# Two-layer graph network with normalisation, feed-forward and routed experts

A Trainium2 kernel in raw Bass, and a series of changes to it. Each change is traced through the code, then its result is given.

The kernel hand-schedules five engine programs that share SBUF buffers through views and are ordered only by named semaphores. For each of the five column blocks of the adjacency matrix, the vector engine builds source and target one-hots in the four-slot rings `S` and `D` inside `H`, and `count_block` on the tensor engine multiplies them into PSUM to count edges. `s_onehot` tells the tensor engine that a slot is filled, and `s_used`, started at `RING`, tells the writer that the slot was consumed a group earlier. The scalar engine takes square roots of degrees and copies transposed chunks out of PSUM while `scale_block` writes the scaled adjacency to `C`. Later stages reuse `H`, `XT`, `FB` and `G` for the feed-forward, three graph layers, routing, and a loop over expert tiles whose rows pass through DRAM.

## The inputs

The reference program's inputs, by name, type and shape:

~~~text
x: float32 [625, 512]
src: int32 [20000]
dst: int32 [20000]
L0_gnn_W_conv: float32 [512, 128]
L0_gnn_b_conv: float32 [128]
L0_gnn_W_lin: float32 [128, 512]
L0_gnn_b_lin: float32 [512]
L0_ffn_Wa: float32 [3, 160, 160]
L0_ffn_ba: float32 [3, 160]
L0_ffn_Ws: float32 [3, 160, 160]
L0_ffn_bs: float32 [3, 160]
L1_gnn_W: float32 [3, 512, 512]
L1_gnn_b: float32 [3, 512]
L1_ffn_Wr: float32 [15, 512]
L1_ffn_br: float32 [15]
L1_ffn_W1: float32 [16, 512, 2048]
L1_ffn_b1: float32 [16, 2048]
L1_ffn_W2: float32 [16, 2048, 512]
L1_ffn_b2: float32 [16, 512]
~~~

## The kernel

This version passes the check below. Parts that the changes do not touch are left out, as marked.

~~~python
from contextlib import ExitStack
import numpy as np
import concourse.bass as bass
from concourse import mybir
F32 = mybir.dt.float32
BF16 = mybir.dt.bfloat16
F16 = mybir.dt.float16
I32 = mybir.dt.int32
U32 = mybir.dt.uint32
ALU = mybir.AluOpType
ACT = mybir.ActivationFunctionType
AX = mybir.AxisListType
N_NODES, DIM, N_EDGES = 625, 512, 20000
NCH = 5
NC = N_NODES // NCH
KD = DIM // 128
HALF = (N_NODES + 1) // 2
NPAD = 2 * HALF
HALVES = ((0, HALF), (HALF, N_NODES))
EPS = 1e-5
RING = 4
GROUP = RING * NC
EG = N_EDGES // GROUP
DW = NC + 1
GE = 160
GM, GT = 128, GE - 128
CASES = 4
NT = CASES + 1
NF = 5
RESULT = 100
NE, HID = 16, 2048
MH = HID // 128
SA, SB_ = 64, 32
SLOTS = SA + SB_
MORE = (N_NODES - 1) // SLOTS
MAX_PAIRS = NE // 2 + -(-MORE // 2)
TAB = 2 * MAX_PAIRS
ROUND = 12582912.0
def build(nc, x, src, dst, Wconv, bconv, Wlin, blin, Wa, ba, Ws, bs, Wg, bg, Wr, br, W1, b1, W2, b2, out):
    ctx = ExitStack()
    with ctx:
        ctx.enter_context(nc.allow_non_contiguous_dma(reason="small bias columns"))
        def sb(name, shape, dt=F32):
            return ctx.enter_context(nc.sbuf_tensor(name, shape, dt))
        def sem(name):
            return ctx.enter_context(nc.semaphore(name))
# ... lines 47 to 50 left out
        XT = sb("XT", [128, 4 * NPAD])
        H = sb("H", [128, NCH * DIM])
        FB = sb("FB", [128, 4 * NPAD])
        C = sb("C", [128, NCH, NPAD])
        G = sb("G", [128, KD * DIM])
# ... lines 56 to 58 left out
        tri16 = sb("tri16", [128, 128], BF16)
        iota_i = XT[:, 1792:1792 + NPAD].bitcast(I32)
        rev_i = H[:, 1504:1504 + NCH * 64].bitcast(I32)
        iota = sb("iota", [128, NPAD], F16)
        rev = sb("rev", [128, NCH, 64], F16)
        stats = sb("stats", [128, NCH, 6])
        mv = sb("mv", [128, NCH, 2])
        rstd = sb("rstd", [128, NCH])
        bconv_c = sb("bconv_c", [128, 1])
        bg_c = sb("bg_c", [128, 2, KD])
        bf_c = sb("bf_c", [128, NT])
        b3_c = sb("b3_c", [2 * CASES, 1])
        br_b = sb("br_b", [128, 15])
        wr_T = sb("wr_T", [128, KD, 15])
        dis_c = sb("dis_c", [128, NCH])
        w3_T = sb("w3_T", [128, NT, 2 * CASES])
        feat = sb("feat", [128, NCH, NF, 2])
        small = sb("small", [128, 728])
        gidx = sb("gidx", [128, NCH], U32)
        ranges = sb("ranges", [1, 3, NCH], I32)
        tab = sb("tab", [1, TAB], I32)
        npairs_t = sb("npairs_t", [1, 1], I32)
        thr_i = sb("thr_i", [128, 16], I32)
        thr = sb("thr", [128, 16])
        lidx = sb("lidx", [128, NCH], U32)
        P = ctx.enter_context(nc.psum_tensor("P", [128, 8, 512], F32))
        assert RING * HALF + RING * DW // 2 <= 1504
        S = H[:, 0:RING * HALF].bitcast(BF16).rearrange("p (r n) -> p r n", r=RING)
        D = H[:, RING * HALF:RING * HALF + RING * DW // 2].bitcast(BF16).rearrange("p (r n) -> p r n", r=RING)
        loops = G[:, 0:NCH * NC].bitcast(BF16)
        ident16 = loops[0:NC, GROUP:GROUP + NC]
        wconv = H[:, 1880:1880 + DIM].rearrange("p (k n) -> p k n", k=KD)
        h0 = FB[:, 1764:1764 + NCH * 128].rearrange("p (c n) -> p c n", c=NCH)
        ei = FB[0:EG, 0:2 * GROUP].bitcast(I32).rearrange("p (s e) -> p s e", s=2)
        er = FB[0:EG, 2 * GROUP:4 * GROUP].rearrange("p (s e) -> p s e", s=2)
        ew = 2 * EG - 1
        ef = small[:, 0:2 * RING * ew].rearrange("p (s j g) -> p s j g", s=2, j=RING)
        blin_b = H[:, 640:640 + DIM]
        dis_r = FB[:, 0:NPAD]
        XTn = XT[:, :].rearrange("p (k n) -> p k n", k=KD)
        FBn = FB[:, :].rearrange("p (k n) -> p k n", k=KD)
        Hn = H[:, :].rearrange("p (c n) -> p c n", c=NCH)
        Gw = G[:, :].rearrange("p (k n) -> p k n", k=KD)
        wlin = XT[:, 0:DIM]
        wnat = XT[:, 640:640 + 5 * 128].rearrange("p (b n) -> p b n", b=5)
        wmid = sb("wmid", [128, 5, 128])
        win = G[:, 1024:1024 + 4 * GE].rearrange("p (c o) -> p c o", c=CASES)
        win_tail = G[:, 1024 + CASES * GE:1024 + CASES * (GE + GT)].rearrange("p (c o) -> p c o", c=CASES)
        fT = G[:, 0:N_NODES]
        y3T = H[0:2 * CASES, 2 * N_NODES:3 * N_NODES]
        agg0 = H[:, 0:N_NODES]
        def ffn_features(layer, t):
            if t < CASES:
                return (FB if layer else XT)[:, t * N_NODES:(t + 1) * N_NODES]
            return H[:, layer * N_NODES:(layer + 1) * N_NODES]
        def ffn_group(g):
            layer, h, t = g // (2 * NT), g // NT % 2, g % NT
            return (layer, t) + HALVES[h]
        bg2_b = FB[:, 0:DIM]
        wr_nat = XT[0:15, 1280:1280 + DIM]
        h_sb = H[:, 0:3 * DIM].rearrange("p (t n) -> p t n", t=3)
        xT = [H[:, 1536 + b * KD * SLOTS:1536 + (b + 1) * KD * SLOTS].rearrange("p (k s) -> p k s", k=KD) for b in range(2)]
        hT = FB[:, 0:MH * SLOTS].rearrange("p (m s) -> p m s", m=MH)
        xr = [XT[0:SLOTS, b * DIM:(b + 1) * DIM] for b in range(2)]
        y_sb = [XT[:, 1024 + b * 384:1024 + (b + 1) * 384] for b in range(2)]
        b1_nat = G[:, 0:256].rearrange("p (h n) -> p h n", h=2)
        b1T = G[:, 256:512]
        bT = [G[:, 512 + b * MH:512 + (b + 1) * MH] for b in range(2)]
        b2g = C[0:NC, :, 0:DIM]
        x_dram = nc.dram_tensor("x_rows", [(TAB + 1) * SLOTS, DIM], F32, kind="Internal").ap()
        y_dram = nc.dram_tensor("y_rows", [TAB * SLOTS, DIM], F32, kind="Internal").ap()
        def sv(at, *dims):
            n = int(np.prod(dims))
            v = small[:, at:at + n]
            names = " ".join(f"d{i}" for i in range(len(dims)))
            if len(dims) > 1:
                v = v.rearrange(f"p ({names}) -> p {names}", **{f"d{i}": d for i, d in enumerate(dims)})
            return v
        leaf = sv(150, NCH, NE)
        oh16 = small[:, 230:230 + NCH * NE // 2].bitcast(BF16).rearrange("p (c e) -> p c e", e=NE)
        s_edges, s_x, s_wconv, s_blin, s_cols = (sem(n) for n in ("edges_in", "x_in", "wconv_in", "blin_in", "cols_in"))
        s_wlin, s_ffnw, s_win, s_gw, s_bg2 = (sem(n) for n in ("wlin_in", "ffnw_in", "win_in", "gnnw_in", "bg2_in"))
        s_w1 = [sem(f"w1_in{b}") for b in range(2)]
        s_w2 = [[sem(f"w2_in{b}_{q}") for q in range(4)] for b in range(2)]
        s_xr = [sem(f"tile_rows_in{b}") for b in range(2)]
        s_iota, s_ident, s_rev, s_ones, s_loops, s_winz, s_xb = (sem(n) for n in
            ("iota_ready", "ident_ready", "rev_ready", "ones_ready", "loops_ready", "win_cleared", "x_plus_blin"))
        s_pool = sem("pool_chain")
        s_zero, s_yz = sem("zeros_ready"), sem("zeros_stored")
        s_dve = sem("dve_chain")
        s_var, s_std, s_ln = sem("var_ready"), sem("std_ready"), sem("layernorm_ready")
        s_tp, s_tpc = sem("transposed"), sem("transposed_copied")
        s_h0, s_h0c = sem("h0_ready"), sem("h0_copied")
        s_onehot, s_used = sem("onehot_ready"), sem("onehot_used")
        s_er, s_mm, s_ecol, s_mmrow, s_range = (sem(n) for n in ("edge_floats", "group_min_max", "edge_columns", "min_max_rows", "ranges_ready"))
        s_blk, s_h0s = sem("block_counted"), sem("h0_scaled")
        s_sq, s_dis, s_disc, s_A = (sem(n) for n in ("sqrt_degree_ready", "dis_ready", "dis_col", "adjacency_ready"))
        s_dcp = sem("dis_col_product")
        s_agg0, s_agg0c, s_lin, s_x1 = sem("agg0_ready"), sem("agg0_copied"), sem("lin_ready"), sem("x1_ready")
        s_feat, s_fT, s_fTc, s_wmid, s_wmidc = (sem(n) for n in ("feat_ready", "featT", "featT_copied", "wmid_T", "wmid_copied"))
        s_fm, s_fd, s_fa, s_y3 = sem("ffn_mm"), sem("ffn_dve_copied"), sem("ffn_act_copied"), sem("ffn_out_ready")
        s_y3c, s_wint = sem("ffn_out_copied"), sem("win_tail_copied")
        s_xsum = sem("x1_plus_norm")
        s_gh, s_ghc, s_ga, s_gac, s_x3 = (sem(n) for n in ("gnn_h", "gnn_h_copied", "gnn_agg", "gnn_agg_copied", "x3_ready"))
        s_wrT, s_wrTc, s_lg, s_oh, s_rank, s_table = (sem(n) for n in ("wr_T", "wr_T_copied", "logits", "onehot16", "ranks", "table_ready"))
        s_scat, s_b2g, s_b1, s_b1T, s_b1Tc, s_x3b = (sem(n) for n in
            ("rows_scattered", "b2_gathered", "b1_in", "b1_transposed", "b1_copied", "x3_plus_b2"))
        s_xT, s_xTc = sem("tile_transposed"), sem("tile_copied")
        s_h, s_hc, s_hT, s_gelu, s_l2 = (sem(n) for n in ("hidden_bank", "hidden_copied", "hidden_transposed", "gelu_done", "expert_out"))
        s_bTc, s_ycp, s_w1u = sem("tile_bias_copied"), sem("y_copied"), sem("w1_rows_used")
        s_yst = [sem(f"y_stored{b}") for b in range(2)]
        s_gat, s_fin, s_out, s_stored = [sem(f"y_gathered{c}") for c in range(NCH)], sem("final_ready"), sem("out_stored"), sem("all_tiles_stored")
        block = ctx.enter_context(nc.Block())
        def rows16(n):
            return ((0, n // 16 * 16), (n // 16 * 16, n))
        n_zero, n_ffnw = [0], [0]
        @block.sync
        def _(sp):
            for i, e in enumerate((src, dst)):
                sp.dma_start(ei[:, i, :], e.rearrange("(g e) -> g e", e=GROUP)).then_inc(s_edges, 16)
# ... lines 179 to 182 left out
            sp.wait_ge(s_zero, 1)
            blk = SLOTS * NCH
            for rows, first in ((x_dram, 0), (y_dram, NE * SLOTS)):
                for at in range(first, rows.shape[0], blk):
                    k = min(blk, rows.shape[0] - at) // SLOTS
                    sp.dma_start(rows[at:at + k * SLOTS, :].rearrange("(p c) n -> p c n", p=SLOTS), xn[0:SLOTS, 0:k, :]).then_inc(s_yz, 16)
                    n_zero[0] += 16
            sp.dma_start(bconv_c[:, :], bconv.rearrange("(p a) -> p a", a=1)).then_inc(s_cols, 16)
# ... lines 191 to 239 left out
            def load_rows(b, i):
                sp.dma_start(xr[b], x_dram[bass.ds(i * SLOTS, SLOTS), :]).then_inc(s_xr[b], 16)
            sp.wait_ge(s_scat, 16 * NCH)
            load_rows(0, 0)
# ... lines 244 to 247 left out
            with sp.Fori(0, pairs - 1) as p:
                for b in range(2):
                    done = 2 * p + b + 1
                    e = sp.value_load(tab[0:1, bass.ds(done + 1, 1)], min_val=0, max_val=NE - 1)
                    for k in range(KD):
                        if k < KD - 1:
                            sp.wait_ge(s_w1u, (done - 1) * (KD - 1) + k + 1)
                        else:
                            sp.wait_ge(s_h, done * 3)
                        sp.dma_start(w1_sb[b][:, k, :], W1[bass.ds(e, 1), k * 128:(k + 1) * 128, :].rearrange("a p n -> (a p) n")).then_inc(s_w1[b], 16)
                    sp.wait_ge(s_xT, done + 1)
                    load_rows(1 - b, done + 2)
                    for q in range(4):
                        sp.wait_ge(s_l2, 4 * (done - 1) + q + 1)
                        sp.dma_start(w2_sb[b][:, 4 * q:4 * q + 4, :],
                                     W2[bass.ds(e, 1), q * DIM:(q + 1) * DIM, :].rearrange("a (m p) n -> p (a m) n", p=128)).then_inc(s_w2[b][q], 16)
            for c in range(NCH):
                sp.wait_ge(s_fin, c + 1)
# ... lines 266 to 269 left out
        def _(pool):
            n = [0]
            def link(ins):
                n[0] += 1
                ins.then_inc(s_pool, 1)
                pool.wait_ge(s_pool, n[0])
            nc.gpsimd.iota(iota_i[:, :], pattern=[[1, NPAD]], base=0, channel_multiplier=0).then_inc(s_iota, 1)
            nc.gpsimd.iota(rev_i, pattern=[[0, NCH * 4], [-1, 16]], base=16, channel_multiplier=0).then_inc(s_rev, 1)
            nc.gpsimd.memset(wnat[:, 4, :], 0.0)
            nc.gpsimd.memset(w3_T[:, :, :], 0.0)
            nc.gpsimd.memset(xn[:, :, :], 0.0).then_inc(s_zero, 1)
            link(nc.gpsimd.memset(ident[:, :], 0.0))
            nc.gpsimd.affine_select(out=ident[:, :], in_=ident[:, :], compare_op=ALU.not_equal, fill=1.0, base=0,
                                    pattern=[[-1, 128]], channel_multiplier=1).then_inc(s_ident, 1)
            nc.gpsimd.iota(thr_i[:, :], pattern=[[SLOTS, 16]], base=SLOTS, channel_multiplier=0).then_inc(s_iota, 1)
            nc.gpsimd.memset(ones[:, :], 1.0).then_inc(s_ones, 1)
            link(nc.gpsimd.memset(ones16[:, :], 1.0))
            nc.gpsimd.affine_select(out=tri16[:, :], in_=ones16[:, :], compare_op=ALU.is_gt, fill=0.0, base=0,
                                    pattern=[[1, 128]], channel_multiplier=-1).then_inc(s_ones, 1)
            link(nc.gpsimd.memset(loops[:, :], 0.0))
            nc.gpsimd.affine_select(out=ident16, in_=ident16, compare_op=ALU.not_equal, fill=1.0, base=0,
# ... lines 291 to 299 left out
            for c in range(NCH):
                nc.gpsimd.indirect_dma_start(out=x_dram[:, :], out_offset=bass.IndirectOffsetOnAxis(ap=gidx[0:NC, c:c + 1], axis=0),
                                             in_=xn[0:NC, c, :], in_offset=None).then_inc(s_scat, 16)
            for c in range(NCH):
                nc.gpsimd.indirect_dma_start(out=b2g[:, c, :], out_offset=None, in_=b2,
                                             in_offset=bass.IndirectOffsetOnAxis(ap=lidx[0:NC, c:c + 1], axis=0)).then_inc(s_b2g, 16)
            pool.wait_ge(s_b2g, 16 * NCH)
            nc.gpsimd.tensor_tensor(xs[0:NC, :, :], xs[0:NC, :, :], b2g, ALU.add).then_inc(s_x3b, 1)
            pairs = pool.value_load(npairs_t[0:1, 0:1], min_val=NE // 2, max_val=MAX_PAIRS)
            for b in range(2):
                pool.wait_ge(s_yst[b], 96 * pairs + 96)
            pool.sem_inc(s_stored, 1)
            pool.wait_ge(s_stored, 1)
            for c in range(NCH):
                nc.gpsimd.indirect_dma_start(out=xn[0:NC, c, :], out_offset=None, in_=y_dram[:, :],
                                             in_offset=bass.IndirectOffsetOnAxis(ap=gidx[0:NC, c:c + 1], axis=0)).then_inc(s_gat[c], 16)
            for c in range(NCH):
                pool.wait_ge(s_gat[c], 16)
        @block.scalar
        def _(act):
            ln_no = [0]
            def sqrt_var():
                ln_no[0] += 1
                act.wait_ge(s_var, ln_no[0])
                nc.scalar.activation(rstd[0:NC, :], rstd[0:NC, :], ACT.Sqrt).then_inc(s_std, 1)
            tp_no = [0]
            def copy_chunk(c, bank):
                tp_no[0] += 1
                act.wait_ge(s_tp, tp_no[0])
                nc.scalar.activation(XTn[:, :, c * NC:(c + 1) * NC], P[:, bank, 0:KD * NC].rearrange("p (k n) -> p k n", k=KD),
                                     ACT.Copy).then_inc(s_tpc, 1)
            def copy_transposed():
                for c in range(NCH):
                    copy_chunk(c, c)
            sqrt_var()
            for t in range(NCH):
                act.wait_ge(s_blk, t + 1)
                nc.scalar.activation(dis_r[0:NC, t * NC:(t + 1) * NC], P[0:NC, 2 * (t % 3) + 1, NC:2 * NC], ACT.Sqrt).then_inc(s_sq, 1)
                if t == 0:
                    act.wait_ge(s_wmid, 1)
                    nc.scalar.activation(wmid[:, 0:4, :], P[:, 6, :].rearrange("p (b n) -> p b n", b=4), ACT.Copy).then_inc(s_wmidc, 1)
                    nc.scalar.activation(wmid[:, 4, :], P[:, 7, 128:256], ACT.Copy).then_inc(s_wmidc, 1)
                    nc.scalar.activation(wr_T[:, :, :], P[:, 7, 0:KD * 15].rearrange("p (k o) -> p k o", k=KD), ACT.Copy).then_inc(s_wmidc, 1)
                else:
                    copy_chunk(t - 1, 6)
            copy_chunk(4, 0)
            act.wait_ge(s_h0, 1)
            nc.scalar.activation(h0[0:NC, 0:4, :], P[0:NC, 7, :].rearrange("p (c n) -> p c n", c=4), ACT.Copy).then_inc(s_h0c, 1)
            act.wait_ge(s_h0, 2)
            nc.scalar.activation(h0[0:NC, 4, :], P[0:NC, 1, 0:128], ACT.Copy).then_inc(s_h0c, 1)
            act.wait_ge(s_cols, 16 * 4)
            for i, (a, b) in enumerate(HALVES):
                act.wait_ge(s_agg0, i + 1)
                nc.scalar.activation(agg0[:, a:b], P[:, 2 + i, 0:b - a], ACT.Identity, bias=bconv_c[:, 0:1]).then_inc(s_agg0c, 1)
            sqrt_var()
            act.wait_ge(s_ffnw, n_ffnw[0])
            for g in range(1, 4 * NT, 2):
                layer, t, a, b = ffn_group(g)
                act.wait_ge(s_fm, g + 1)
                nc.scalar.activation(ffn_features(layer, t)[:, a:b], P[:, g % 8, 0:b - a], ACT.Relu,
                                     bias=(bf_c[:, t:t + 1] if layer else 0.0)).then_inc(s_fa, 1)
            act.wait_ge(s_y3, 2)
            nc.scalar.activation(y3T[:, HALF:N_NODES], P[0:2 * CASES, 5, 0:N_NODES - HALF], ACT.Identity, bias=b3_c[:, 0:1]).then_inc(s_y3c, 1)
            sqrt_var()
            copy_transposed()
            for l in range(2):
                for g in range(2 * KD):
                    m, (a, b) = g // 2, HALVES[g % 2]
                    act.wait_ge(s_ga, l * (2 * KD) + g + 1)
                    nc.scalar.activation(XTn[:, m, a:b], P[:, (5 + g) % 8, 0:b - a], ACT.Relu,
                                         bias=bg_c[:, l, m:m + 1]).then_inc(s_gac, 1)
            sqrt_var()
            copy_transposed()
            act.sem_inc(s_ycp, 1)
            for b in range(2):
                act.sem_inc(s_yst[b], 96)
            act.wait_ge(s_table, 1)
            pairs = act.value_load(npairs_t[0:1, 0:1], min_val=NE // 2, max_val=MAX_PAIRS)
            with act.Fori(0, pairs) as p:
                for b in range(2):
                    i = 2 * p + b
                    act.wait_ge(s_bTc, i + 1)
                    for rd in range(2):
                        act.wait_ge(s_hT, 3 * i + rd + 1)
                        for c in range(8):
                            m = 8 * rd + c
                            g = nc.scalar.activation(hT[:, m, 0:SA], P[:, 3 + rd, c * SA:(c + 1) * SA], ACT.Gelu, bias=bT[b][:, m:m + 1])
                            if c % 4 == 3:
                                g.then_inc(s_gelu, 1)
                    act.wait_ge(s_hT, 3 * i + 3)
                    for m in range(MH):
                        g = nc.scalar.activation(hT[:, m, SA:SLOTS], P[:, 0, m * SB_:(m + 1) * SB_], ACT.Gelu, bias=bT[b][:, m:m + 1])
                        if m % 4 == 3:
                            g.then_inc(s_gelu, 1)
                    act.wait_ge(s_l2, 4 * i + 4)
                    act.wait_ge(s_yst[b], 96 * p + 96)
                    nc.scalar.activation(y_sb[b][:, 256:384], P[:, 5, 0:128], ACT.Copy)
                    nc.scalar.activation(y_sb[b][:, 0:256], P[:, 7, 0:256], ACT.Copy).then_inc(s_ycp, 1)
                    act.wait_ge(s_ycp, i + 2)
                    for g in range(2):
                        act.dma_start(y_dram[bass.ds(i * SLOTS, SA), g * 256:(g + 1) * 256], y_sb[b][g * SA:(g + 1) * SA, 0:256]).then_inc(s_yst[b], 16)
                    for g in range(4):
                        act.dma_start(y_dram[bass.ds(i * SLOTS + SA, SB_), g * 128:(g + 1) * 128], y_sb[b][g * SB_:(g + 1) * SB_, 256:384]).then_inc(s_yst[b], 16)
        @block.tensor
        def _(pe):
            pe.wait_ge(s_ident, 1)
            pe.wait_ge(s_er, 1)
            for i in range(2):
                for j in range(RING):
                    at = (i * RING + j) * EG
                    t = nc.tensor.transpose(P[0:NC, 6, at:at + EG], er[:, i, j * NC:(j + 1) * NC], ident[0:EG, 0:EG])
            t.then_inc(s_ecol, 1)
            pe.wait_ge(s_mm, 1)
            for i in range(2):
                mm = nc.tensor.matmul(P[0:1, 7, i * EG:(i + 1) * EG], stats[0:EG, 0, i:i + 1], ident[0:EG, 0:EG], start=True, stop=True)
            mm.then_inc(s_mmrow, 1)
            pe.wait_ge(s_ones, 2)
            pe.wait_ge(s_loops, 1)
            pe.wait_ge(s_range, 1)
            def count_block(t):
                b0 = 2 * (t % 3)
                odd = t % 2
                if t >= 3:
                    pe.wait_ge(s_A, t - 2)
                length = pe.value_load(ranges[0:1, 1, t:t + 1], min_val=1, max_val=EG)
                base = pe.value_load(ranges[0:1, 2, t:t + 1], min_val=0, max_val=NCH * EG)
                nc.tensor.matmul(P[0:NC, b0, 0:4 * NC], ident16, loops[0:NC, 0:4 * NC], start=True, stop=False, skip_group_check=True)
                nc.tensor.matmul(P[0:NC, b0 + 1, 0:2 * NC], ident16, loops[0:NC, 0:2 * NC], start=True, stop=False, skip_group_check=True)
                with pe.Fori(0, length) as u:
                    for j in range(RING):
                        pe.wait_ge(s_onehot, (base + u) * RING + j + 1)
                        hot = D[0:NC, j, odd:odd + NC]
                        for m in range(NCH):
                            nc.tensor.matmul(P[0:NC, b0 + m // 4, (m % 4) * NC:(m % 4 + 1) * NC], S[0:NC, j, m * NC:(m + 1) * NC], hot,
                                             start=False, stop=False, skip_group_check=True)
                        nc.tensor.matmul(P[0:NC, b0 + 1, NC:2 * NC], ones16[0:NC, 0:NC], hot,
                                         start=False, stop=False, skip_group_check=True).then_inc(s_used, 1)
                nc.tensor.matmul(P[0:NC, b0 + 1, NC:2 * NC], ones16[0:NC, 0:NC], ident16, start=False, stop=False, skip_group_check=True)
                w = GROUP - t * NC
                nc.tensor.matmul(P[0:NC, b0, 0:4 * NC], ident16, loops[0:NC, w:w + 4 * NC], start=False, stop=True, skip_group_check=True)
                nc.tensor.matmul(P[0:NC, b0 + 1, 0:2 * NC], ident16, loops[0:NC, w + 4 * NC:w + 6 * NC],
                                 start=False, stop=True, skip_group_check=True).then_inc(s_blk, 1)
            def transpose_chunk(c, bank):
                for k in range(KD):
                    t = nc.tensor.transpose(P[:, bank, k * NC:(k + 1) * NC], xn[0:NC, c, k * 128:(k + 1) * 128], ident[0:NC, 0:NC])
                t.then_inc(s_tp, 1)
            def conv_chunk(c, bank, at):
                pe.wait_ge(s_tpc, c + 1)
                for k in range(KD):
                    mm = nc.tensor.matmul(P[0:NC, bank, at:at + 128], XTn[:, k, c * NC:(c + 1) * NC],
                                          wconv[:, k, :], start=(k == 0), stop=(k == KD - 1))
                if c >= 3:
                    mm.then_inc(s_h0, 1)
            count_block(0)
            pe.wait_ge(s_ffnw, n_ffnw[0])
            pe.wait_ge(s_range, 1)
            for k in range(5):
                bank, at = (6, k * 128) if k < 4 else (7, 128)
# ... lines 458 to 475 left out
            def transpose_norm():
                ln_no[0] += 1
                pe.wait_ge(s_ln, ln_no[0])
                for c in range(NCH):
                    transpose_chunk(c, c)
# ... lines 481 to 541 left out
            def gnn_h(l):
                pe.wait_ge(s_gw, 16 * (l + 1))
                for c in range(NCH):
                    for k in range(KD):
                        mm = nc.tensor.matmul(P[0:NC, c, :], XTn[:, k, c * NC:(c + 1) * NC], Gw[:, k, :], start=(k == 0), stop=(k == KD - 1))
                    mm.then_inc(s_gh, 1)
# ... lines 548 to 585 left out
            def transpose_rows(use, b):
                pe.wait_ge(s_xr[b], 16 * use)
                for k in range(KD):
                    t = nc.tensor.transpose(P[:, 6, k * SLOTS:(k + 1) * SLOTS], xr[b][:, k * 128:(k + 1) * 128], ident[0:SLOTS, 0:SLOTS])
                t.then_inc(s_xT, 1)
# ... lines 591 to 618 left out
                    def second_a(q):
                        pe.wait_ge(s_w2[b][q], 16 * (p + 1))
                        pe.wait_ge(s_gelu, 8 * i + q + 1)
                        for m in range(4 * q, 4 * q + 4):
                            for g in range(2):
                                nc.tensor.matmul(P[g * SA:(g + 1) * SA, 7, 0:256], hT[:, m, 0:SA], w2_sb[b][:, m, g * 256:(g + 1) * 256],
                                                 start=(m == 0), stop=(m == MH - 1))
                    def second_b(q):
                        pe.wait_ge(s_gelu, 8 * i + 4 + q + 1)
                        for m in range(4 * q, 4 * q + 4):
                            for g in range(4):
                                mm = nc.tensor.matmul(P[g * SB_:(g + 1) * SB_, 5, 0:128], hT[:, m, SA:SLOTS], w2_sb[b][:, m, g * 128:(g + 1) * 128],
                                                      start=(m == 0), stop=(m == MH - 1))
                        mm.then_inc(s_l2, 1)
# ... lines 633 to 645 left out
        def _(dve):
            n = [0]
            def link(ins):
                n[0] += 1
                ins.then_inc(s_dve, 1)
                dve.wait_ge(s_dve, n[0])
# ... lines 652 to 655 left out
            nc.vector.tensor_reduce(stats[0:EG, 0, 0:1], er[:, 1, :], AX.X, ALU.min)
            nc.vector.tensor_reduce(stats[0:EG, 0, 1:2], er[:, 1, :], AX.X, ALU.max).then_inc(s_mm, 1)
            dve.wait_ge(s_iota, 2)
            nc.vector.tensor_copy(thr[:, :], thr_i[:, :])
# ... lines 660 to 664 left out
            lo, hi, cnt, cum5 = (small[0:1, 640 + 5 * i:645 + 5 * i] for i in range(4))
            first = iota[0:1, 0:NCH * NC].rearrange("p (t n) -> p t n", n=NC)[:, :, 0:1].to_broadcast([1, NCH, EG])
            ts(up, iota[0:1, 0:EG], 1.0, None, ALU.add)
            ts(down, iota[0:1, 0:EG], -1.0, float(EG), ALU.mult, ALU.add)
            dve.wait_ge(s_ecol, 1)
            nc.vector.tensor_copy(ef[0:NC, :, :, 0:EG], P[0:NC, 6, 0:2 * RING * EG].rearrange("p (s j g) -> p s j g", s=2, j=RING))
            dve.wait_ge(s_mmrow, 1)
            link(tt(dif, P[0:1, 7, EG:2 * EG].unsqueeze(1).to_broadcast([1, NCH, EG]), first, ALU.subtract))
            link(ts(occ, dif, 0.0, None, ALU.is_ge))
            link(tt(dif, P[0:1, 7, 0:EG].unsqueeze(1).to_broadcast([1, NCH, EG]), first, ALU.subtract))
            link(stt(occ, dif, float(NC), occ, ALU.is_lt, ALU.mult))
            link(tt(dif, occ, down.unsqueeze(1).to_broadcast([1, NCH, EG]), ALU.mult))
            link(tt(occ, occ, up.unsqueeze(1).to_broadcast([1, NCH, EG]), ALU.mult))
            nc.vector.tensor_reduce(lo, dif, AX.X, ALU.max)
            link(nc.vector.tensor_reduce(hi, occ, AX.X, ALU.max))
            link(ts(lo, lo, -1.0, float(EG), ALU.mult, ALU.add))
            link(ts(lo, lo, float(EG - 1), None, ALU.min))
            link(tt(cnt, hi, lo, ALU.subtract))
            link(ts(cnt, cnt, 1.0, None, ALU.max))
            dve.wait_ge(s_ones, 2)
            link(nc.vector.tensor_tensor_scan(cum5, ones[0:1, 0:NCH], cnt, 0.0, ALU.mult, ALU.add))
            nc.vector.tensor_copy(ranges[0:1, 0, :], lo)
            nc.vector.tensor_copy(ranges[0:1, 1, :], cnt)
            tt(ranges[0:1, 2, :], cum5, cnt, ALU.subtract).then_inc(s_range, 1)
            dve.wait_ge(s_range, 1)
            dve.sem_inc(s_used, RING)
            def onehots(t):
                lo_g = dve.value_load(ranges[0:1, 0, t:t + 1], min_val=0, max_val=EG - 1)
                length = dve.value_load(ranges[0:1, 1, t:t + 1], min_val=1, max_val=EG)
                base = dve.value_load(ranges[0:1, 2, t:t + 1], min_val=0, max_val=NCH * EG)
                even = t * NC - t % 2
                with dve.Fori(0, length) as u:
                    for j in range(RING):
                        dve.wait_ge(s_used, (base + u) * RING + j + 1)
                        ts(S[0:NC, j, :], iota[0:NC, :], ef[0:NC, 0, j, bass.ds(lo_g + u, 1)], None, ALU.is_equal)
                        ts(D[0:NC, j, :], iota[0:NC, even:even + DW], ef[0:NC, 1, j, bass.ds(lo_g + u, 1)], None,
                           ALU.is_equal).then_inc(s_onehot, 1)
            def scale_block(t):
                cols = slice(t * NC, (t + 1) * NC)
                row = dis_r[0:NC, cols]
                dve.wait_ge(s_sq, t + 1)
                nc.vector.reciprocal(row, row).then_inc(s_dis, 1)
                dve.wait_ge(s_dis, t + 1)
                b0 = 2 * (t % 3)
                tt(C[0:NC, 0:4, cols], P[0:NC, b0, 0:4 * NC].rearrange("p (m n) -> p m n", m=4),
                   row.unsqueeze(1).to_broadcast([NC, 4, NC]), ALU.mult)
                tt(C[0:NC, 4, cols], P[0:NC, b0 + 1, 0:NC], row, ALU.mult).then_inc(s_A, 1)
            ln_no = [0]
            def norm(chunk_ready=None):
                for c in range(NCH):
                    if chunk_ready:
                        chunk_ready(c)
                    last = nc.vector.bn_stats(stats[0:NC, c, :], xs[0:NC, c, :])
                link(last)
                for c in range(NCH):
                    last = nc.vector.bn_aggr(mv[0:NC, c, :], stats[0:NC, c, :])
                link(last)
                ts(rstd[0:NC, :], mv[0:NC, :, 1], EPS, None, ALU.add).then_inc(s_var, 1)
                ln_no[0] += 1
                dve.wait_ge(s_std, ln_no[0])
# ... lines 725 to 742 left out
            def x1_chunk(c):
                dve.wait_ge(s_lin, c + 1)
                tt(xs[0:NC, c, :], xs[0:NC, c, :], P[0:NC, c, :], ALU.add).then_inc(s_x1, 1)
                dve.wait_ge(s_x1, c + 1)
# ... lines 747 to 775 left out
            dve.wait_ge(s_y3, 1)
            ts(y3T[:, 0:HALF], P[0:2 * CASES, 4, 0:HALF], b3_c[:, 0:1], None, ALU.add).then_inc(s_y3c, 1)
            dve.wait_ge(s_y3, 3)
            y3 = P[0:NC, 6, 0:2 * CASES * NCH].rearrange("p (c n) -> p c n", c=NCH)
# ... lines 780 to 795 left out
            with dve.Fori(0, 3) as l:
                for c in range(NCH):
                    dve.wait_ge(s_gh, l * NCH + c + 1)
                    ts(Hn[0:NC, c, :], P[0:NC, c, :], dis_c[0:NC, c:c + 1], None, ALU.mult).then_inc(s_ghc, 1)
            dve.wait_ge(s_bg2, 16)
            def x3_chunk(c):
                dve.wait_ge(s_ga, 4 * KD + c + 1)
                link(tt(xn[0:NC, c, :], P[0:NC, (5 + c) % 8, :], bg2_b[0:NC, :], ALU.add))
                stt(xs[0:NC, c, :], xn[0:NC, c, :], 0.0, xs[0:NC, c, :], ALU.max, ALU.add).then_inc(s_x3, 1)
                dve.wait_ge(s_x3, c + 1)
# ... lines 806 to 834 left out
            def picked(to, values):
                link(tt(pick[0:NC], leaf[0:NC], values, ALU.mult))
                link(nc.vector.tensor_reduce(to[0:NC, :], pick[0:NC], AX.X, ALU.add))
# ... lines 838 to 851 left out
            link(nc.vector.tensor_reduce(more[0:1, 4:5], more[0:1, 0:4], AX.X, ALU.add))
            ts(npairs_t[0:1, :], more[0:1, 4:5], float(NE // 2), None, ALU.add).then_inc(s_table, 1)
            dve.wait_ge(s_b1T, 1)
            nc.vector.tensor_copy(b1T, P[:, 5, 0:256]).then_inc(s_b1Tc, 1)
            def copy_inputs(i, b):
                dve.wait_ge(s_xT, i + 1)
                nc.vector.tensor_copy(xT[b], P[:, 6, 0:KD * SLOTS].rearrange("p (k s) -> p k s", k=KD)).then_inc(s_xTc, 1)
            dve.wait_ge(s_table, 1)
            copy_inputs(0, 0)
            dve.wait_ge(s_b1Tc, 1)
            pairs = dve.value_load(npairs_t[0:1, 0:1], min_val=NE // 2, max_val=MAX_PAIRS)
            with dve.Fori(0, pairs) as p:
                for b in range(2):
                    i = 2 * p + b
                    e = dve.value_load(tab[0:1, bass.ds(i, 1)], min_val=0, max_val=NE - 1)
                    for t in range(2):
                        dve.wait_ge(s_h, 3 * i + t + 1)
                        nc.vector.tensor_copy(h_sb[:, t, :], P[:, t, :]).then_inc(s_hc, 1)
                    nc.vector.tensor_copy(bT[b], b1T[:, bass.ds(e * MH, MH)]).then_inc(s_bTc, 1)
                    dve.wait_ge(s_h, 3 * i + 3)
                    nc.vector.tensor_copy(h_sb[:, 2, :], P[:, 2, :]).then_inc(s_hc, 1)
# ... lines 873 to 877 left out
_INS = ["x", "src", "dst", "L0_gnn_W_conv", "L0_gnn_b_conv", "L0_gnn_W_lin", "L0_gnn_b_lin", "L0_ffn_Wa", "L0_ffn_ba",
        "L0_ffn_Ws", "L0_ffn_bs", "L1_gnn_W", "L1_gnn_b", "L1_ffn_Wr", "L1_ffn_br", "L1_ffn_W1", "L1_ffn_b1",
        "L1_ffn_W2", "L1_ffn_b2"]
def kernel(**inputs):
# ... lines 882 to 887 left out
    for name in _INS:
        a = _np.ascontiguousarray(inputs[name])
        arrays[f"in_{name}"] = a
        args.append(nc.dram_tensor(f"in_{name}", a.shape, _mybir.dt.from_np(a.dtype), kind="ExternalInput").ap())
    args.append(nc.dram_tensor("out_0", (N_NODES, DIM), _mybir.dt.float32, kind="ExternalOutput").ap())
# ... lines 893 to 896 left out
~~~

## The check

Each version is built for the chip and then run in the instruction-level simulator with its race detector on. The run must end, and the outputs must be finite and agree with the reference within bounds. A version can fail by a data race (a PSUM bank conflict among them), a semaphore race, a deadlock, NaN or inf, wrong values, a read of memory that it has not written, or a refusal by the build. The simulator fills memory that was never written with NaN and refuses most reads of bytes that still belong to an earlier tile.

## Change 1, to the kernel above

This one passes the check and is taken as given; some later changes start from it.

~~~diff
--- before.py
+++ after.py
@@ -22,6 +22,7 @@
 GROUP = RING * NC
 EG = N_EDGES // GROUP
 DW = NC + 1
+ACT_D = 3
 GE = 160
 GM, GT = 128, GE - 128
 CASES = 4
@@ -82,6 +83,7 @@
         thr = sb("thr", [128, 16])
         lidx = sb("lidx", [128, NCH], U32)
         P = ctx.enter_context(nc.psum_tensor("P", [128, 8, 512], F32))
+        sqd = H[:, 1504:1504 + (ACT_D * DW + 1) // 2].bitcast(BF16)[:, 0:ACT_D * DW].rearrange("p (r n) -> p r n", r=ACT_D)
         assert RING * HALF + RING * DW // 2 <= 1504
         S = H[:, 0:RING * HALF].bitcast(BF16).rearrange("p (r n) -> p r n", r=RING)
         D = H[:, RING * HALF:RING * HALF + RING * DW // 2].bitcast(BF16).rearrange("p (r n) -> p r n", r=RING)
@@ -151,6 +153,7 @@
         s_h0, s_h0c = sem("h0_ready"), sem("h0_copied")
         s_onehot, s_used = sem("onehot_ready"), sem("onehot_used")
         s_er, s_mm, s_ecol, s_mmrow, s_range = (sem(n) for n in ("edge_floats", "group_min_max", "edge_columns", "min_max_rows", "ranges_ready"))
+        s_near, s_dhot, s_go = sem("square_distances"), sem("target_onehot_ready"), sem("group_start")
         s_blk, s_h0s = sem("block_counted"), sem("h0_scaled")
         s_sq, s_dis, s_disc, s_A = (sem(n) for n in ("sqrt_degree_ready", "dis_ready", "dis_col", "adjacency_ready"))
         s_dcp = sem("dis_col_product")
@@ -331,8 +334,29 @@
             def copy_transposed():
                 for c in range(NCH):
                     copy_chunk(c, c)
+            act.wait_ge(s_range, 1)
+            act.wait_ge(s_ones, 2)
+            def target_onehots(t):
+                lo_g = act.value_load(ranges[0:1, 0, t:t + 1], min_val=0, max_val=EG - 1)
+                length = act.value_load(ranges[0:1, 1, t:t + 1], min_val=1, max_val=EG)
+                base = act.value_load(ranges[0:1, 2, t:t + 1], min_val=0, max_val=NCH * EG)
+                even = t * NC - t % 2
+                with act.Fori(0, length) as u:
+                    act.wait_ge(s_dhot, (base + u) * ACT_D + ACT_D)
+                    act.sem_inc(s_go, 1)
+                    for j in range(ACT_D):
+                        near = nc.scalar.activation(sqd[0:NC, j, :], iota[0:NC, even:even + DW], ACT.Square,
+                                                    bias=ef[0:NC, 1, j, bass.ds(lo_g + u, 1)], scale=-1.0)
+                    near.then_inc(s_near, 1)
+                    act.wait_ge(s_near, base + u + 1)
+                    for j in range(ACT_D):
+                        act.wait_ge(s_used, (base + u) * RING + j + 1)
+                        nc.scalar.activation(D[0:NC, j, :], sqd[0:NC, j, :], ACT.Relu, bias=ones[0:NC, 0:1], scale=-1.0).then_inc(s_dhot, 1)
+            target_onehots(0)
             sqrt_var()
             for t in range(NCH):
+                if t < NCH - 1:
+                    target_onehots(t + 1)
                 act.wait_ge(s_blk, t + 1)
                 nc.scalar.activation(dis_r[0:NC, t * NC:(t + 1) * NC], P[0:NC, 2 * (t % 3) + 1, NC:2 * NC], ACT.Sqrt).then_inc(s_sq, 1)
                 if t == 0:
@@ -428,6 +452,8 @@
                 with pe.Fori(0, length) as u:
                     for j in range(RING):
                         pe.wait_ge(s_onehot, (base + u) * RING + j + 1)
+                        if j < ACT_D:
+                            pe.wait_ge(s_dhot, (base + u) * ACT_D + ACT_D + j + 1)
                         hot = D[0:NC, j, odd:odd + NC]
                         for m in range(NCH):
                             nc.tensor.matmul(P[0:NC, b0 + m // 4, (m % 4) * NC:(m % 4 + 1) * NC], S[0:NC, j, m * NC:(m + 1) * NC], hot,
@@ -688,6 +714,7 @@
             tt(ranges[0:1, 2, :], cum5, cnt, ALU.subtract).then_inc(s_range, 1)
             dve.wait_ge(s_range, 1)
             dve.sem_inc(s_used, RING)
+            dve.sem_inc(s_dhot, ACT_D)
             def onehots(t):
                 lo_g = dve.value_load(ranges[0:1, 0, t:t + 1], min_val=0, max_val=EG - 1)
                 length = dve.value_load(ranges[0:1, 1, t:t + 1], min_val=1, max_val=EG)
@@ -696,9 +723,10 @@
                 with dve.Fori(0, length) as u:
                     for j in range(RING):
                         dve.wait_ge(s_used, (base + u) * RING + j + 1)
-                        ts(S[0:NC, j, :], iota[0:NC, :], ef[0:NC, 0, j, bass.ds(lo_g + u, 1)], None, ALU.is_equal)
-                        ts(D[0:NC, j, :], iota[0:NC, even:even + DW], ef[0:NC, 1, j, bass.ds(lo_g + u, 1)], None,
-                           ALU.is_equal).then_inc(s_onehot, 1)
+                        hot = ts(S[0:NC, j, :], iota[0:NC, :], ef[0:NC, 0, j, bass.ds(lo_g + u, 1)], None, ALU.is_equal)
+                        if j >= ACT_D:
+                            hot = ts(D[0:NC, j, :], iota[0:NC, even:even + DW], ef[0:NC, 1, j, bass.ds(lo_g + u, 1)], None, ALU.is_equal)
+                        hot.then_inc(s_onehot, 1)
             def scale_block(t):
                 cols = slice(t * NC, (t + 1) * NC)
                 row = dis_r[0:NC, cols]
~~~

## Change 2, on top of change 1

~~~diff
--- before.py
+++ after.py
@@ -22,7 +22,7 @@
 GROUP = RING * NC
 EG = N_EDGES // GROUP
 DW = NC + 1
-ACT_D = 3
+ACT_D = 2
 GE = 160
 GM, GT = 128, GE - 128
 CASES = 4
~~~

The change lowers `ACT_D` from 3 to 2, so that slot 2 of `D` is built in `onehots` and `sqd` holds two rows. Two things are to be checked: whether the `s_dhot` start value, increments and wait thresholds all follow `ACT_D`, and whether each slot of `D` has exactly one writer, whose semaphore `count_block` waits on before it reads the slot.

`dve.sem_inc(s_dhot, ACT_D)` now starts `s_dhot` at 2, and two `Relu` instructions per group add 1 each. For group g = `base + u` the scalar engine waits for 2g + 2, the start plus every `Relu` of earlier groups, so group 0 waits for no `Relu` and `sqd` is overwritten only after its last read. `count_block` waits for 2g + 2 + j + 1, which is `Relu` j of that group. `sqd` takes 253 // 2 = 126 float columns, 252 bf16, two rows of 126, so all counts follow `ACT_D`.

Slots 0 and 1 of `D` come from the `Relu`. `if j >= ACT_D` gives slots 2 and 3 to `onehots`, where `hot.then_inc(s_onehot, 1)` sits on the `D` write, behind the `S` write in a queue the Trainium skill's PSUM page calls strict FIFO. `count_block` waits for 4g + j + 1. The `s_used` wait already guarding `S` slot 2 covers `D` slot 2, and the scalar engine loses one wait per group. Each slot has one announced writer, and no wait is added that could close a circle.

Verdict: it passes the check.

Result: the version passed the check.

## Change 3, to the kernel above

This one passes the check and is taken as given; a later change starts from it.

~~~diff
--- before.py
+++ after.py
@@ -22,6 +22,7 @@
 GROUP = RING * NC
 EG = N_EDGES // GROUP
 DW = NC + 1
+ACT_D = 2
 GE = 160
 GM, GT = 128, GE - 128
 CASES = 4
@@ -82,6 +83,7 @@
         thr = sb("thr", [128, 16])
         lidx = sb("lidx", [128, NCH], U32)
         P = ctx.enter_context(nc.psum_tensor("P", [128, 8, 512], F32))
+        sqd = H[:, 1504:1504 + (ACT_D * DW + 1) // 2].bitcast(BF16)[:, 0:ACT_D * DW].rearrange("p (r n) -> p r n", r=ACT_D)
         assert RING * HALF + RING * DW // 2 <= 1504
         S = H[:, 0:RING * HALF].bitcast(BF16).rearrange("p (r n) -> p r n", r=RING)
         D = H[:, RING * HALF:RING * HALF + RING * DW // 2].bitcast(BF16).rearrange("p (r n) -> p r n", r=RING)
~~~

## Change 4, on top of change 3

~~~diff
--- before.py
+++ after.py
@@ -698,9 +698,10 @@
                 with dve.Fori(0, length) as u:
                     for j in range(RING):
                         dve.wait_ge(s_used, (base + u) * RING + j + 1)
-                        ts(S[0:NC, j, :], iota[0:NC, :], ef[0:NC, 0, j, bass.ds(lo_g + u, 1)], None, ALU.is_equal)
-                        ts(D[0:NC, j, :], iota[0:NC, even:even + DW], ef[0:NC, 1, j, bass.ds(lo_g + u, 1)], None,
-                           ALU.is_equal).then_inc(s_onehot, 1)
+                        hot = ts(S[0:NC, j, :], iota[0:NC, :], ef[0:NC, 0, j, bass.ds(lo_g + u, 1)], None, ALU.is_equal)
+                        if j >= ACT_D:
+                            hot = ts(D[0:NC, j, :], iota[0:NC, even:even + DW], ef[0:NC, 1, j, bass.ds(lo_g + u, 1)], None, ALU.is_equal)
+                        hot.then_inc(s_onehot, 1)
             def scale_block(t):
                 cols = slice(t * NC, (t + 1) * NC)
                 row = dis_r[0:NC, cols]
~~~

The change makes `onehots` write `D` only for slots from `ACT_D` up, and attaches the `s_onehot` increment to the last one-hot written for each slot. Two things are to be checked: whether every slot of `D` that `count_block` reads as `hot` is written for the current group before that read, and whether `s_onehot` still rises exactly once per slot.

In the version it starts from, `onehots` writes `D[0:NC, j, :]` for j = 0 to 3. With `ACT_D = 2` the guard `if j >= ACT_D` leaves j = 2 and 3, so slots 0 and 1, columns 1252 to 1377 of `H`, lose that write. `S` ends at column 1251 and `rev_i` begins at 1504. `y3T`, `Hn` and `h_sb` do cover these columns, but they are filled after `s_y3`, `s_gh` and `s_h`, stages behind the tensor engine's `count_block(0)`. Slot 0 therefore holds nothing when counting starts.

`hot.then_inc(s_onehot, 1)` still runs once per j, four times a group, so the count itself is right. For slots 0 and 1, however, it announces only `S`.

In `count_block(0)`, with `base` 0, u = 0 and j = 0, the wait is `s_onehot` ≥ 1, met by the write of `S` slot 0. The first matmul over m then takes `hot = D[0:NC, j, odd:odd + NC]` and reads the never-written bytes of `H`. Whatever those bytes hold would enter the edge counts.

Verdict: it reads memory that it has not written, or goes out of bounds.

Result: the version read memory that it had not written, or went out of bounds.

~~~text
RuntimeError: Attempt to read data for sbuf tensor H (id: 13) accessed memory that's uninitialized
~~~

## Change 5, on top of change 1

~~~diff
--- before.py
+++ after.py
@@ -723,10 +723,9 @@
                 with dve.Fori(0, length) as u:
                     for j in range(RING):
                         dve.wait_ge(s_used, (base + u) * RING + j + 1)
-                        hot = ts(S[0:NC, j, :], iota[0:NC, :], ef[0:NC, 0, j, bass.ds(lo_g + u, 1)], None, ALU.is_equal)
-                        if j >= ACT_D:
-                            hot = ts(D[0:NC, j, :], iota[0:NC, even:even + DW], ef[0:NC, 1, j, bass.ds(lo_g + u, 1)], None, ALU.is_equal)
-                        hot.then_inc(s_onehot, 1)
+                        ts(S[0:NC, j, :], iota[0:NC, :], ef[0:NC, 0, j, bass.ds(lo_g + u, 1)], None, ALU.is_equal)
+                        ts(D[0:NC, j, :], iota[0:NC, even:even + DW], ef[0:NC, 1, j, bass.ds(lo_g + u, 1)], None,
+                           ALU.is_equal).then_inc(s_onehot, 1)
             def scale_block(t):
                 cols = slice(t * NC, (t + 1) * NC)
                 row = dis_r[0:NC, cols]
~~~

The change makes `onehots` write all `RING` slots of `D` on the vector engine again, while `target_onehots` on the scalar engine keeps writing the first `ACT_D`. Two things are to be checked: whether a semaphore orders the two engines' writes to each shared slot of `D`, and whether `count_block` reads a slot only after every write to it for that group.

At the first slot of the first group `base`, u and j are 0. The vector engine waits for `s_used` ≥ 1, writes `S` slot 0, then writes `D` slot 0 and increments `s_onehot`. The scalar engine's `Relu` into the same `D` slot also waits for `s_used` ≥ 1. `dve.sem_inc(s_used, RING)` has already raised it to 4, so both waits are open. `s_range` and the initial `s_dhot` count of 3 precede `onehots`; `s_near` is raised by the scalar engine's own squares. `target_onehots` never waits on `s_onehot`, and `onehots` never waits on `s_dhot`. Two engines thus write slot 0 of `D` in `H` with neither ordered after the other.

`count_block` waits for `s_onehot` ≥ 1 and, since `ACT_D` is 3, for `s_dhot` ≥ 0 + 3 + 0 + 1 = 4, so its read follows both writes. Each formula gives 1 on a match of integers and 0 elsewhere, so the slot would hold the same values whichever write landed last. The race detector still refuses the unordered pair of writes at slot 0.

Verdict: it fails with a data race.

Result: the version failed with a data race.

~~~text
RaceCondition: Single-core race (core 0)
WRITE(H) without proper synchronization with prior op WRITE(H) which is DVE instruction #27, but this WRITE is only synchronized with DVE instructions through #25.
Prior Instruction I-2505 : DVE TensorScalarPtr out=[dt.bfloat16@H_set+2504:[[5120, 125], [1, 126]]] in=[dt.float16@iota_set:[[626, 125], [1, 126]], dt.float32@small_set:R[DVE_tmp_2510][[728, 125], [1, 1]]] op0=AluOpType.is_equal reverse0=False op1=AluOpType.bypass reverse1=False apply_transpose=False is_tensor_scalar_addr=False is_scalar_tensor_tensor=False is_tensor_tensor_scan=False negate_second_output=False  update:S[onehot_ready]++1
[cut]
~~~
